# A change to a kernel

A Trainium2 kernel in Tile for eight cores. Each change is traced through the code before it is run; then its result is given, and at the end why.

## The inputs

From the reference program:

~~~python
kernel_name = 'mk_prb_d1_jaxref_r4_78d7f6'
_drawn_inputs = setup_float32
def setup_float32(seed: int=0):
    np.random.seed(seed)
    _w = jnp.asarray
    def _L0_attn_setup():
        import jax, jax.numpy as jnp
        import numpy as np
        D_MODEL = 256
        D_STATE = 16
        D_CONV = 4
        EXPAND = 2
        D_INNER = D_MODEL * EXPAND
        B_SZ = 2
        SEQ = 1024
        key = jax.random.key(0)
        ks = jax.random.split(key, 11)
        rn = lambda i, shape, scale=1.0: jax.random.normal(ks[i], shape, jnp.float32) * scale
        return {'x': rn(0, (B_SZ, SEQ, D_MODEL)), 'W_in': rn(1, (D_MODEL, D_INNER), D_MODEL ** (-0.5)), 'b_in': rn(2, (D_INNER,), 0.01), 'conv_w': rn(3, (D_INNER, 1, D_CONV), 0.1), 'conv_b': rn(4, (D_INNER,), 0.01), 'A': rn(5, (D_STATE, D_STATE), 0.1), 'Bp': rn(6, (D_STATE,)), 'Cp': rn(7, (D_STATE,)), 'Dp': rn(8, (1,)), 'W_out': rn(9, (D_INNER, D_MODEL), D_INNER ** (-0.5)), 'b_out': rn(10, (D_MODEL,), 0.01)}
    _L0_attn_in = _L0_attn_setup()
    def _L0_ffn_setup():
        import jax, jax.numpy as jnp
        import numpy as np
        NUM_HEADS = 16
        TOP_K = 2
        key = jax.random.key(0)
        ks = jax.random.split(key, 5)
        B, S, D, E = (4, 512, 256, 8)
        scale = 0.02
        return {'x': jax.random.normal(ks[0], (B, S, D), dtype=jnp.float32), 'W_qkv': jax.random.normal(ks[1], (D, 3 * D), dtype=jnp.float32) * scale, 'b_qkv': jnp.zeros((3 * D,), dtype=jnp.float32), 'W_gate': jax.random.normal(ks[2], (D, E), dtype=jnp.float32) * scale, 'b_gate': jnp.zeros((E,), dtype=jnp.float32), 'W_experts': jax.random.normal(ks[3], (E, D, D), dtype=jnp.float32) * scale, 'b_experts': jnp.zeros((E, D), dtype=jnp.float32)}
    _L0_ffn_in = _L0_ffn_setup()
    _d = {'L0_attn_x': _L0_attn_in['x'], 'L0_attn_W_in': _L0_attn_in['W_in'], 'L0_attn_b_in': _L0_attn_in['b_in'], 'L0_attn_conv_w': _L0_attn_in['conv_w'], 'L0_attn_conv_b': _L0_attn_in['conv_b'], 'L0_attn_A': _L0_attn_in['A'], 'L0_attn_Bp': _L0_attn_in['Bp'], 'L0_attn_Cp': _L0_attn_in['Cp'], 'L0_attn_Dp': _L0_attn_in['Dp'], 'L0_attn_W_out': _L0_attn_in['W_out'], 'L0_attn_b_out': _L0_attn_in['b_out'], 'L0_ffn_W_qkv': _L0_ffn_in['W_qkv'], 'L0_ffn_b_qkv': _L0_ffn_in['b_qkv'], 'L0_ffn_W_gate': _L0_ffn_in['W_gate'], 'L0_ffn_b_gate': _L0_ffn_in['b_gate'], 'L0_ffn_W_experts': _L0_ffn_in['W_experts'], 'L0_ffn_b_experts': _L0_ffn_in['b_experts']}
    _x0 = _d['L0_attn_x']
    _d['L0_attn_x'] = jax.random.normal(jax.random.fold_in(jax.random.key(0), 1), (8, 512, 256), dtype=_x0.dtype)
    del _x0
    return _d
def setup_float32(seed=0):
    import zlib
    import numpy as np
    out = dict(_drawn_inputs(seed))
    spreads = {'L0_ffn_b_qkv': (0.0, 0.1),
     'L0_ffn_b_gate': (0.0, 0.273),
     'L0_ffn_b_experts': (0.0, 0.361)}
    factors = {'L0_attn_b_in': 8.0, 'L0_attn_b_out': 6.082, 'L0_ffn_W_qkv': 4.433}
    for name, (base, spread) in spreads.items():
        noise = np.random.default_rng([zlib.crc32(name.encode()), seed]).standard_normal(out[name].shape)
        drawn = base * np.exp(spread * noise) if base else spread * noise
        out[name] = jnp.asarray(drawn.astype(out[name].dtype))
    for name, factor in factors.items():
        out[name] = (out[name] * factor).astype(out[name].dtype)
    return out
def setup_inputs():
    return {k: jnp.asarray(v).astype(jnp.bfloat16) for k, v in setup_float32(0).items()}
~~~

## The kernel

This version passes the check below. Lines that stand in the diff are not repeated here, as marked.

~~~python
import concourse.bass as bass
import concourse.tile as tile
from concourse import mybir
from concourse.libnrt import PhysicalAddress, get_dma_mask_from_physical, logical_to_physical_core_id
BF = mybir.dt.bfloat16
F32 = mybir.dt.float32
ALU = mybir.AluOpType
AF = mybir.ActivationFunctionType
AX = mybir.AxisListType
ENG = mybir.EngineType
ALL = ("core_a", "core_b", "hbm")
def input_shard_spec():
    return {"L0_attn_x": (ALL, None, None)}
def kernel(tc: tile.TileContext, ins: dict, outs: list) -> None:
    nc = tc.nc
    with (
        tc.sbuf_pool(name="const", bufs=1) as cp,
        tc.sbuf_pool(name="work", bufs=2) as wp,
        tc.sbuf_pool(name="pt", bufs=14) as ptp,
# ... lines 20 to 26 stand in the diff
    ts = bass.ts
    with tc.collective(replica_groups=[list(range(8))], shared_outs=[e[:] for e in every], sems=4) as cc:
        for arm in tc.SwitchCoreId([ENG.Pool, ENG.SP], n=128):
            rank = arm.logical % 8
            base = arm.logical - rank
            dst = PhysicalAddress.from_phys(logical_to_physical_core_id(base))
            if rank == 0:
                cc.wait_entry_barrier(synchronizes=[e[:] for e in every])
                total = 0
                for r in range(1, 8):
                    m = get_dma_mask_from_physical(logical_to_physical_core_id(base + r), dst.phys)
                    total += bin(m).count("1")
                for s in range(4):
                    nc.sync.dma_start(out=out[0, ts(s, 128), :], in_=o_sb[s][:])
                    cc.wait_inc(cc.sems[s], total, acquire=[every[s][:]])
                    nc.sync.dma_start(out=out[1:8, ts(s, 128), :].rearrange("r p d -> p r d"), in_=every[s][:])
            else:
                mask = get_dma_mask_from_physical(int(arm) % 128, dst.phys)
# ... lines 45 to 50 stand in the diff
    kp = nc.dram_tensor("kp_scratch", [1, 640], BF)
    cd = nc.dram_tensor("c_scratch", [32, 128], BF)
    x = ins["L0_attn_x"]
    x_sb = cp.tile([128, 4, 256], BF, name="x_sb")
    xv = x[0, :, :].rearrange("(s p) d -> p s d", p=128)
    nc.sync.dma_start(out=x_sb[:, 0:2, :], in_=xv[:, 0:2, :])
    nc.scalar.dma_start(out=x_sb[:, 2:4, :], in_=xv[:, 2:4, :])
    a_bf = cp.tile([16, 32], BF, name="a_bf")
    A = ins["L0_attn_A"]
    nc.scalar.dma_start(out=a_bf[:, 0:16], in_=A[:, :])
    nc.scalar.dma_start(out=a_bf[:, 16:32], in_=A[:, :].rearrange("i j -> j i"))
    wqkv = cp.tile([128, 2, 768], BF, name="wqkv")
    wv = ins["L0_ffn_W_qkv"][:, :].rearrange("(c p) n -> p c n", p=128)
    nc.sync.dma_start(out=wqkv[:, :, 0:512], in_=wv[:, :, 0:512])
    bq_bf = cp.tile([128, 6], BF, name="bq_bf")
    nc.sync.dma_start(out=bq_bf[:], in_=ins["L0_ffn_b_qkv"][:].rearrange("(c p) -> p c", p=128))
    bc_bf = cp.tile([16, 2], BF, name="bc_bf")
    nc.sync.dma_start(out=bc_bf[:, 0:1], in_=ins["L0_attn_Bp"][:].unsqueeze(1))
    nc.sync.dma_start(out=bc_bf[:, 1:2], in_=ins["L0_attn_Cp"][:].unsqueeze(1))
    nc.sync.dma_start(out=wqkv[:, :, 512:768], in_=wv[:, :, 512:768])
    wones = cp.tile([128, 512], BF, name="wones")
    V.memset(wones[:], 1.0)
    ones = wones[:, 0:128]
    dum = cp.tile([128, 1], F32, name="dum")
    V.memset(dum[:], 0.0)
    zk = cp.tile([1, 128], BF, name="zk")
    V.memset(zk[:], 0.0)
    eps = cp.tile([128, 1], F32, name="eps")
    V.memset(eps[:], 1e-5)
    S.activation(out=dum[:], in_=dum[:], func=AF.Sqrt)
    ident = cp.tile([128, 128], BF, name="ident")
    P.affine_select(out=ident[:], in_=ones, pattern=[[-1, 128]], base=0, channel_multiplier=1,
                    compare_op=ALU.is_equal, fill=0.0)
    wg = cp.tile([128, 2, 8], BF, name="wg")
    P.dma_start(out=wg[:], in_=ins["L0_ffn_W_gate"][:, :].rearrange("(c p) n -> p c n", p=128))
    bg = cp.tile([128, 8], BF, name="bg")
    P.dma_start(out=bg[:], in_=ins["L0_ffn_b_gate"][:].unsqueeze(0).broadcast_to([128, 8]))
    ones_f = cp.tile([128, 4, 2], F32, name="ones_f")
    P.memset(ones_f[:], 1.0)
    blk = cp.tile([128, 4, 2], F32, name="blk")
    P.affine_select(out=blk[:], in_=ones_f[:], pattern=[[-32, 4], [-16, 2]], base=0, channel_multiplier=1,
                    compare_op=ALU.is_ge, fill=0.0)
    P.affine_select(out=blk[:], in_=blk[:], pattern=[[32, 4], [16, 2]], base=15, channel_multiplier=-1,
                    compare_op=ALU.is_ge, fill=0.0)
    vext = cp.tile([128, 4, 16, 17], BF, name="vext")
    P.memset(vext[:, :, :, 16:17], 1.0)
    S0 = cp.tile([16, 32], F32, name="S0")
    X = cp.tile([16, 16], F32, name="Xall")
    Y = cp.tile([16, 32], F32, name="Yall")
    P.tensor_copy(out=X[:, 0:1], in_=bc_bf[:, 0:1])
    P.tensor_copy(out=Y[:, 0:1], in_=bc_bf[:, 1:2])
    nc.sync.dma_start(out=kp[0:1, 0:128], in_=zk[:])
    d_bf = cp.tile([1, 1], BF, name="d_bf")
    nc.sync.dma_start(out=d_bf[:], in_=ins["L0_attn_Dp"][:].unsqueeze(1))
    cw_bf = cp.tile([128, 4, 4], BF, name="cw_bf")
    nc.sync.dma_start(out=cw_bf[:], in_=ins["L0_attn_conv_w"][:, 0, :].rearrange("(c p) j -> p c j", p=128))
    cb_bf = cp.tile([128, 4, 2], BF, name="cb_bf")
    nc.sync.dma_start(out=cb_bf[:, :, 0], in_=ins["L0_attn_conv_b"][:].rearrange("(c p) -> p c", p=128))
    nc.sync.dma_start(out=cb_bf[:, :, 1], in_=ins["L0_attn_b_in"][:].rearrange("(c p) -> p c", p=128))
    win = cp.tile([128, 2, 512], BF, name="win")
    nc.sync.dma_start(out=win[:], in_=ins["L0_attn_W_in"][:, :].rearrange("(c p) n -> p c n", p=128))
    wex = cp.tile([128, 8, 2, 256], BF, name="wex")
    for e2 in range(2):
# ... lines 114 to 144 stand in the diff
    rstd = cp.tile([128, 4], F32, name="rstd")
    xn = cp.tile([128, 4, 256], BF, name="xn")
    xnT = cp.tile([128, 2, 512], BF, name="xnT")
    for h in range(2):
        for s in (2 * h, 2 * h + 1):
            V.bn_stats(out=st6[:, s, :], in_=x_sb[:, s, :])
        for s in (2 * h, 2 * h + 1):
            V.bn_aggr(out=mv[:, s, :], in_=st6[:, s, :])
        S.activation(out=rstd[:, ts(h, 2)], in_=mv[:, ts(h, 2), 1], func=AF.Sqrt, bias=eps[:])
    S.activation(out=dum[:], in_=dum[:], func=AF.Exp)
    S.activation(out=S0[:], in_=a_bf[:], func=AF.Tanh)
    for h in range(2):
        V.reciprocal(out=rstd[:, ts(h, 2)], in_=rstd[:, ts(h, 2)])
        for s in (2 * h, 2 * h + 1):
            V.tensor_scalar(out=xn[:, s, :], in0=x_sb[:, s, :], scalar1=mv[:, s, 0:1], scalar2=rstd[:, s:s + 1],
                            op0=ALU.subtract, op1=ALU.mult)
    for h in range(2):
        tp = scp.tile([128, 2, 2, 128], BF, name="tp", tag="sc")
        for si in range(2):
            for c in range(2):
                T.transpose(out=tp[:, c, si, :], in_=xn[:, h * 2 + si, ts(c, 128)], identity=ident[:])
        dummy(2 - h)
        V.tensor_copy(out=xnT[:, :, ts(h, 256)], in_=tp[:].rearrange("p c s t -> p c (s t)"))
    mk = cp.tile([128, 2], F32, name="mk")
    bq = cp.tile([128, 6], F32, name="bq")
    V.tensor_reduce(out=mk[:], in_=blk[:].rearrange("p g e -> p e g"), axis=AX.X, op=ALU.add)
    V.tensor_copy(out=bq[:], in_=bq_bf[:])
# ... lines 172 to 220 stand in the diff
    gm = cp.tile([128, 4, 8], F32, name="gm")
    gi = cp.tile([128, 4, 8], mybir.dt.uint32, name="gi")
    gf = cp.tile([128, 4, 2], F32, name="gf")
    ge = cp.tile([128, 4, 8], F32, name="ge")
    sel = cp.tile([128, 4, 2, 8], F32, name="sel")
    gs = cp.tile([128, 4], F32, name="gs")
    cmb = cp.tile([128, 8, 4], BF, name="cmb")
    io_i = cp.tile([128, 8], mybir.dt.int32, name="io_i")
# ... lines 229 to 266 stand in the diff
    P.memset(upad[:, :, 0:8], 0.0)
    P.memset(brow[:], 0.0)
    P.memset(cT[:], 0.0)
    P.memset(cT[0:32, :], 1.0)
    jrev = cp.tile([128, 128], BF, name="jrev")
    P.affine_select(out=jrev[:], in_=ones, pattern=[[1, 128]], base=-127, channel_multiplier=1,
                    compare_op=ALU.is_equal, fill=0.0)
    nc.sync.dma_start(out=brow[0:8, :], in_=ins["L0_ffn_b_experts"][:, :])
    nc.sync.dma_start(out=brow[8:9, :], in_=ins["L0_attn_b_out"][:].unsqueeze(0))
    nc.sync.dma_start(out=brow[9:10, :], in_=ins["L0_ffn_b_qkv"][512:768].unsqueeze(0))
    cw = cp.tile([128, 4, 4], F32, name="cw")
# ... lines 278 to 424 stand in the diff
~~~

## The check

Each version is built for the chip and then run in the instruction-level simulator with its race detector on. The run must end, and the outputs must be finite and agree with the reference within bounds. A version can fail by a data race, a semaphore race, a deadlock, NaN or inf, wrong values, a read of memory that it has not written, or a refusal by the build. The simulator fills memory that was never written with NaN and refuses most reads of bytes that still belong to an earlier tile. Tile gives a tile its slot at its first write; tiles of one tag take their slots in the order in which the code first writes them, while other ready work may be reordered; a deadlock over slots is found when the kernel is built.

## Change 1, to the kernel above

~~~diff
--- before.py
+++ after.py
@@ -20,7 +20,7 @@
         tc.psum_pool(name="sc", bufs=5) as scp,
         tc.psum_pool(name="mm", bufs=1) as mmp,
     ):
-        if True:
+        with tc.manual_schedule(engines={ENG.PE, ENG.Activation, ENG.DVE, ENG.Pool, ENG.SP}):
             o_sb, every = _body(tc, nc, ins, cp, wp, ptp, scp, mmp)
             _gather(tc, nc, outs[0], o_sb, every)
 def _gather(tc, nc, out, o_sb, every):
@@ -45,6 +45,50 @@
                 for s in range(4):
                     cc.remote_dma(every[s][:, rank - 1, :], o_sb[s][:], remote_sem=cc.sems[s],
                                   pid=dst.pnc, routing_id=dst.rid, dma_engine_mask=mask)
+POOL_CONV = (0,)
+class _Stage:
+    def __init__(self, name, engs, fn, deps, alloc, free, prio, bonus, lag):
+        self.name, self.engs, self.fn, self.deps = name, engs, fn, deps
+        self.alloc, self.free, self.prio, self.bonus, self.lag = alloc, free, prio, bonus, lag
+    def run(self):
+        self.fn(self.eng, self.bank)
+def _order(stages, clock, banks):
+    clock, banks = dict(clock), dict(banks)
+    lat = 0.12
+    done, order, todo = {}, [], list(stages)
+    holder = {h: b for b, h in banks.items() if isinstance(h, str)}
+    while todo:
+        best = None
+        for t in todo:
+            if any(d not in done for d in t.deps):
+                continue
+            bank, ready = None, 0.0
+            if t.alloc:
+                free = [(at, b) for b, at in banks.items() if not isinstance(at, str)]
+                if not free:
+                    continue
+                ready, bank = min(free)
+            for eng, cost in t.engs.items():
+                at = max([clock[eng], ready] + [done[d][0] + (lat if done[d][1] != eng else 0.06) for d in t.deps])
+                key = (at - t.bonus + (cost if len(t.engs) > 1 else 0.0) * 0.5, t.prio)
+                if at <= clock[eng] + t.bonus:
+                    key = (clock[eng], t.prio)
+                if best is None or key < best[0]:
+                    best = (key, t, eng, cost, at, bank)
+        _, t, eng, cost, at, bank = best
+        t.eng, t.bank = eng, bank
+        end = at + cost
+        clock[eng] = end
+        done[t.name] = (end + t.lag, eng)
+        if t.alloc:
+            holder[t.alloc] = bank
+            banks[bank] = t.alloc
+        if t.free:
+            banks[holder.pop(t.free)] = end + lat
+        t.at = at
+        order.append(t)
+        todo.remove(t)
+    return order
 def _body(tc, nc, ins, cp, wp, ptp, scp, mmp):
     ts = bass.ts
     V, P, S, T = nc.vector, nc.gpsimd, nc.scalar, nc.tensor
@@ -114,31 +158,12 @@
         nc.sync.dma_start(out=wex[:, ts(e2, 4), :, :],
                           in_=ins["L0_ffn_W_experts"][ts(e2, 4), :, :].rearrange("e (c p) n -> p e c n", p=128))
     wout = cp.tile([128, 4, 256], BF, name="wout")
-    def general(shape, dt=F32, tag="gen"):
-        return mmp.tile(shape, dt, name=tag, tag=tag)
-    warm = general([128, 512], tag="acc")
+    def general(shape, dt=F32, bank=0):
+        return mmp.tile(shape, dt, name=f"b{bank}", tag=f"b{bank}")
+    warm = general([128, 512], bank=2)
     def dummy(n):
         for _ in range(n):
             T.matmul(warm[:, 0:256], lhsT=ones, rhs=wones[:, 0:256], start=True, stop=True)
-    st = {"S": S0}
-    def chain(step, tag="acc"):
-        small = general([16, 64], tag=tag)
-        sc_ = st["S"]
-        PW, PT = sc_[:, 0:16], sc_[:, 16:32]
-        if step < 8:
-            T.matmul(small[:, 0:16], lhsT=PT, rhs=PW, start=True, stop=True)
-            T.matmul(small[:, 16:32], lhsT=PW, rhs=PT, start=True, stop=True)
-        n = 2 ** step if step < 4 else 2 ** (step - 4)
-        if step < 4:
-            T.matmul(small[:, 32:32 + n], lhsT=PT, rhs=X[:, 0:n], start=True, stop=True)
-        else:
-            T.matmul(small[:, 32:32 + n], lhsT=PW, rhs=Y[:, 0:n], start=True, stop=True)
-        if step < 8:
-            s2 = cp.tile([16, 32], F32, name=f"S{step + 1}")
-            V.tensor_copy(out=s2[:], in_=small[:, 0:32])
-            st["S"] = s2
-        dst = X if step < 4 else Y
-        V.tensor_copy(out=dst[:, n:2 * n], in_=small[:, 32:32 + n])
     dummy(18)
     st6 = cp.tile([128, 4, 6], F32, name="st6")
     mv = cp.tile([128, 4, 2], F32, name="mv")
@@ -172,49 +197,82 @@
     qT = [cp.tile([128, 512], BF, name=f"qT{m}") for m in range(2)]
     kT = [[cp.tile([128, 512], BF, name=f"kT{m}{e}") for e in range(2)] for m in range(2)]
     qk_ps = {}
-    def qk_mm(m):
-        ps = qk_ps[m] = (general([128, 512], tag="gen"), general([128, 512], tag="moe"))
+    def qk_mm(m, w, bank):
+        ps = qk_ps[m, w] = general([128, 512], bank=bank)
         for h in range(2):
-            for w in (1, 0):
-                for c in range(2):
-                    T.matmul(ps[w][:, ts(h, 256)], lhsT=wqkv[:, c, w * 256 + m * 128:w * 256 + (m + 1) * 128],
-                             rhs=xnT[:, c, ts(h, 256)], start=(c == 0), stop=(c == 1))
+            for c in range(2):
+                T.matmul(ps[:, ts(h, 256)], lhsT=wqkv[:, c, w * 256 + m * 128:w * 256 + (m + 1) * 128],
+                         rhs=xnT[:, c, ts(h, 256)], start=(c == 0), stop=(c == 1))
+    def bias_evac(eng, out, ps, bias):
+        if eng == "ACT":
+            S.activation(out=out, in_=ps, func=AF.Identity, bias=bias)
+        else:
+            V.tensor_scalar(out=out, in0=ps, scalar1=bias, scalar2=None, op0=ALU.add)
+    def q_evac(m, eng):
+        bias_evac(eng, qT[m][:], qk_ps[m, 0][:], bq[:, m:m + 1])
     def k_evac(m, e):
-        V.tensor_scalar(out=kT[m][e][:], in0=qk_ps[m][1][:], scalar1=bq[:, 2 + m:3 + m],
+        V.tensor_scalar(out=kT[m][e][:], in0=qk_ps[m, 1][:], scalar1=bq[:, 2 + m:3 + m],
                         scalar2=mk[:, e:e + 1], op0=ALU.add, op1=ALU.mult)
+    st = {"S": S0}
+    stages = []
+    def add(name, eng, cost, fn, deps=(), alloc=None, free=None, prio=50, bonus=0.0, lag=0.0):
+        stages.append(_Stage(name, eng if isinstance(eng, dict) else {eng: cost}, fn, tuple(deps), alloc, free, prio,
+                             bonus, lag))
     t_att = cp.tile([128, 4, 256], F32, name="t_att")
-    pts = {}
-    def batch(k):
+    pts, units, accs = {}, {}, {}
+    def scores(k):
         s, m, e = k // 4, (k // 2) % 2, k % 2
-        units = [scp.tile([128, 4, 128], F32, name="s_ps", tag="sc") for _ in range(4)]
+        for r in range(4):
+            units[k, r] = scp.tile([128, 4, 128], F32, name="s_ps", tag="sc")
         for kt in range(4):
             for r in range(4):
-                T.matmul(units[r][:, kt, :], lhsT=kT[m][e][32 * r:32 * r + 32, ts(kt, 128)],
+                T.matmul(units[k, r][:, kt, :], lhsT=kT[m][e][32 * r:32 * r + 32, ts(kt, 128)],
                          rhs=qT[m][32 * r:32 * r + 32, ts(s, 128)], start=True, stop=True)
+    def exps(k, r):
+        pt = pts[k, r] = ptp.tile([128, 4, 128], BF, name="pt")
+        S.activation(out=pt[:], in_=units.pop((k, r))[:], func=AF.Exp, scale=0.25)
+    def pv(i, e, bank):
+        m = i % 2
+        if e == 0:
+            accs[i] = general([128, 8, 17], bank=bank)
+        acc = accs[i]
         for r in range(4):
-            pt = ptp.tile([128, 4, 128], BF, name="pt")
-            S.activation(out=pt[:], in_=units[r][:], func=AF.Exp, scale=0.25)
-            pts[4 * k + r] = pt
-    def pv(i):
+            pt = pts.pop((2 * i + e, r))
+            hl = 2 * r + e
+            for kt in range(4):
+                T.matmul(acc[:, hl, :], lhsT=pt[:, kt, :], rhs=vext[:, kt, m * 8 + hl, :],
+                         start=(kt == 0), stop=(kt == 3))
+    def norm(i):
         s, m = i // 2, i % 2
-        acc = general([128, 8, 17], tag="acc")
-        for e in range(2):
-            for r in range(4):
-                pt = pts.pop(8 * i + 4 * e + r)
-                hl = 2 * r + e
-                for kt in range(4):
-                    T.matmul(acc[:, hl, :], lhsT=pt[:, kt, :], rhs=vext[:, kt, m * 8 + hl, :],
-                             start=(kt == 0), stop=(kt == 3))
+        acc = accs.pop(i)
         rc = wp.tile([128, 8], F32, name="rc")
         V.reciprocal(out=rc[:], in_=acc[:, :, 16])
         V.tensor_tensor(out=t_att[:, s, ts(m, 128)].rearrange("p (h d) -> p h d", d=16),
                         in0=acc[:, :, 0:16], in1=rc[:].unsqueeze(2).to_broadcast([128, 8, 16]), op=ALU.mult)
-    tasks = []
-    def task(cost, slot=0):
-        def deco(f):
-            tasks.append((cost, slot, f))
-            return f
-        return deco
+    add("k01", "DVE", 0.72, lambda e, b: k_evac(0, 1), free="k0", prio=5)
+    add("q1mm", "PE", 0.55, lambda e, b: qk_mm(1, 0, b), alloc="q1", prio=10)
+    add("k1mm", "PE", 0.55, lambda e, b: qk_mm(1, 1, b), alloc="k1", prio=10)
+    add("q1", {"ACT": 0.57, "DVE": 0.66}, 0, lambda e, b: q_evac(1, e), ["q1mm"], free="q1", prio=10)
+    add("k10", "DVE", 0.72, lambda e, b: k_evac(1, 0), ["k1mm"], prio=10)
+    add("k11", "DVE", 0.72, lambda e, b: k_evac(1, 1), ["k1mm", "k10"], free="k1", prio=20)
+    for k in range(16):
+        kk = ("", "k01", "k10", "k11")[k % 4]
+        deps = [kk] if kk else []
+        if (k // 2) % 2:
+            deps.append("q1")
+        if k:
+            deps.append(f"E{k - 1}.2")
+        if k == 0:
+            deps.append("start")
+        add(f"S{k}", "PE", 0.48, lambda e, b, k=k: scores(k), deps, prio=0, bonus=0.3)
+        for r in range(4):
+            add(f"E{k}.{r}", "ACT", 0.478, lambda e, b, k=k, r=r: exps(k, r), [f"S{k}"], prio=2, bonus=0.1)
+    for i in range(8):
+        for e_ in range(2):
+            deps = ["V0", "V1", f"E{2 * i + e_}.3"] + ([f"P{i}.0"] if e_ else [])
+            add(f"P{i}.{e_}", "PE", 0.43, lambda e, b, i=i, e_=e_: pv(i, e_, b), deps,
+                alloc=None if e_ else f"acc{i}", prio=40 if i < 7 else 3)
+        add(f"N{i}", "DVE", 0.35, lambda e, b, i=i: norm(i), [f"P{i}.1"], free=f"acc{i}", prio=8)
     cbc = cp.tile([128, 8, 512], BF, name="cbc")
     xc = [[cp.tile([128, 2, 256], BF, name=f"xc{h}{e}") for e in range(8)] for h in range(2)]
     g = cp.tile([128, 4, 8], F32, name="g")
@@ -229,38 +287,45 @@
     io_f = cp.tile([128, 8], F32, name="io_f")
     P.iota(io_i[:], pattern=[[1, 8]], base=0, channel_multiplier=0)
     P.tensor_copy(out=io_f[:], in_=io_i[:])
-    qk_mm(0)
-    S.activation(out=qT[0][:], in_=qk_ps[0][0][:], func=AF.Identity, bias=bq[:, 0:1])
-    k_evac(0, 0)
-    chain(0)
-    batch(0)
-    k_evac(0, 1)
-    lg = general([128, 4, 8])
-    for s in range(4):
-        for c in range(2):
-            T.matmul(lg[:, s, :], lhsT=xnT[:, c, ts(s, 128)], rhs=wg[:, c, :], start=(c == 0), stop=(c == 1))
-    V.tensor_tensor(out=g[:], in0=lg[:], in1=bg[:].unsqueeze(1).to_broadcast([128, 4, 8]), op=ALU.add)
-    chain(1)
-    for s in range(4):
-        V.max(out=gm[:, s, :], in_=g[:, s, :])
-    V.tensor_tensor(out=ge[:], in0=g[:], in1=gm[:, :, 0:1].to_broadcast([128, 4, 8]), op=ALU.subtract)
-    S.activation(out=ge[:], in_=ge[:], func=AF.Exp)
-    qk_mm(1)
-    chain(2)
-    S.activation(out=qT[1][:], in_=qk_ps[1][0][:], func=AF.Identity, bias=bq[:, 1:2])
-    k_evac(1, 0)
-    batch(1)
-    chain(3)
-    for s in range(4):
-        V.max_index(out=gi[:, s, :], in_max=gm[:, s, :], in_values=g[:, s, :])
-    V.tensor_copy(out=gf[:], in_=gi[:, :, 0:2])
-    V.tensor_tensor(out=sel[:], in0=gf[:].unsqueeze(3).to_broadcast([128, 4, 2, 8]),
-                    in1=io_f[:].unsqueeze(1).unsqueeze(1).to_broadcast([128, 4, 2, 8]), op=ALU.is_equal)
-    V.tensor_reduce(out=gs[:], in_=ge[:], axis=AX.X, op=ALU.add)
-    V.reciprocal(out=gs[:], in_=gs[:])
-    V.tensor_tensor(out=ge[:], in0=ge[:], in1=gs[:].unsqueeze(2).to_broadcast([128, 4, 8]), op=ALU.mult)
-    V.tensor_tensor(out=sel[:, :, 0, :], in0=sel[:, :, 0, :], in1=sel[:, :, 1, :], op=ALU.add)
-    V.tensor_tensor(out=cmb[:].rearrange("p e s -> p s e"), in0=ge[:], in1=sel[:, :, 0, :], op=ALU.mult)
+    def gate_mm(b):
+        lg = st["lg"] = general([128, 4, 8], bank=b)
+        for s in range(4):
+            for c in range(2):
+                T.matmul(lg[:, s, :], lhsT=xnT[:, c, ts(s, 128)], rhs=wg[:, c, :], start=(c == 0), stop=(c == 1))
+    def gate_max():
+        V.tensor_tensor(out=g[:], in0=st["lg"][:], in1=bg[:].unsqueeze(1).to_broadcast([128, 4, 8]), op=ALU.add)
+        for s in range(4):
+            V.max(out=gm[:, s, :], in_=g[:, s, :])
+        V.tensor_tensor(out=ge[:], in0=g[:], in1=gm[:, :, 0:1].to_broadcast([128, 4, 8]), op=ALU.subtract)
+    def gate_top2():
+        for s in range(4):
+            V.max_index(out=gi[:, s, :], in_max=gm[:, s, :], in_values=g[:, s, :])
+        V.tensor_copy(out=gf[:], in_=gi[:, :, 0:2])
+        V.tensor_tensor(out=sel[:], in0=gf[:].unsqueeze(3).to_broadcast([128, 4, 2, 8]),
+                        in1=io_f[:].unsqueeze(1).unsqueeze(1).to_broadcast([128, 4, 2, 8]), op=ALU.is_equal)
+        V.tensor_tensor(out=sel[:, :, 0, :], in0=sel[:, :, 0, :], in1=sel[:, :, 1, :], op=ALU.add)
+    def gate_comb():
+        V.tensor_reduce(out=gs[:], in_=ge[:], axis=AX.X, op=ALU.add)
+        V.reciprocal(out=gs[:], in_=gs[:])
+        V.tensor_tensor(out=ge[:], in0=ge[:], in1=gs[:].unsqueeze(2).to_broadcast([128, 4, 8]), op=ALU.mult)
+        V.tensor_tensor(out=cmb[:].rearrange("p e s -> p s e"), in0=ge[:], in1=sel[:, :, 0, :], op=ALU.mult)
+    def c_tr(b):
+        cps = st["cps"] = general([32, 128], BF, bank=b)
+        T.transpose(out=cps[:], in_=cmb[:].rearrange("p e s -> p (e s)"), identity=ident[:])
+    def c_out():
+        csb = cp.tile([32, 128], BF, name="csb")
+        V.tensor_copy(out=csb[:], in_=st["cps"][:])
+        nc.sync.dma_start(out=cd[:, :], in_=csb[:])
+        nc.sync.dma_start(out=cbc[:].rearrange("p e t -> p (e t)"),
+                          in_=cd[:, :].rearrange("r t -> (r t)").unsqueeze(0).broadcast_to([128, 4096]))
+        nc.sync.dma_start(out=cT[0:8, :], in_=cd[:, :].rearrange("(e s) t -> e (s t)", e=8))
+    add("lg", "PE", 0.35, lambda e, b: gate_mm(b), alloc="lg", prio=6)
+    add("gmax", "DVE", 0.75, lambda e, b: gate_max(), ["lg"], free="lg", prio=7)
+    add("gexp", "ACT", 0.12, lambda e, b: S.activation(out=ge[:], in_=ge[:], func=AF.Exp), ["gmax"], prio=1)
+    add("gtop", "DVE", 0.75, lambda e, b: gate_top2(), ["gmax"], prio=15)
+    add("gcmb", "DVE", 0.6, lambda e, b: gate_comb(), ["gtop", "gexp"], prio=15)
+    add("ctr", "PE", 0.15, lambda e, b: c_tr(b), ["gcmb"], alloc="cps", prio=4)
+    add("cout", "DVE", 0.15, lambda e, b: c_out(), ["ctr"], free="cps", prio=4, lag=7.5)
     brow = cp.tile([128, 256], BF, name="brow")
     cT = cp.tile([128, 512], BF, name="cT")
     upad = cp.tile([128, 4, 520], BF, name="upad")
@@ -278,147 +343,165 @@
     cb = cp.tile([128, 4, 2], F32, name="cb")
     V.tensor_copy(out=cb[:], in_=cb_bf[:])
     V.tensor_copy(out=cw[:], in_=cw_bf[:])
-    def c_task():
-        cps = general([32, 128], BF)
-        T.transpose(out=cps[:], in_=cmb[:].rearrange("p e s -> p (e s)"), identity=ident[:])
-        csb = cp.tile([32, 128], BF, name="csb")
-        V.tensor_copy(out=csb[:], in_=cps[:])
-        nc.sync.dma_start(out=cd[:, :], in_=csb[:])
-        nc.sync.dma_start(out=cbc[:].rearrange("p e t -> p (e t)"),
-                          in_=cd[:, :].rearrange("r t -> (r t)").unsqueeze(0).broadcast_to([128, 4096]))
-        nc.sync.dma_start(out=cT[0:8, :], in_=cd[:, :].rearrange("(e s) t -> e (s t)", e=8))
-        nc.sync.dma_start(out=wout[:], in_=ins["L0_attn_W_out"][:, :].rearrange("(c p) n -> p c n", p=128))
-    def v_task(s2):
-        ps = general([128, 2, 256], tag="moe")
+    def v_mm(s2, b):
+        ps = st["v", s2] = general([128, 2, 256], bank=b)
         for si in range(2):
             for c in range(2):
                 T.matmul(ps[:, si, :], lhsT=xnT[:, c, ts(s2 * 2 + si, 128)], rhs=wqkv[:, c, 512:768],
                          start=(c == 0), stop=(c == 1))
-        V.tensor_copy(out=vext[:, 2 * s2:2 * s2 + 2, :, 0:16], in_=ps[:].rearrange("p s (h d) -> p s h d", d=16))
+    def v_evac(s2):
+        V.tensor_copy(out=vext[:, 2 * s2:2 * s2 + 2, :, 0:16],
+                      in_=st["v", s2][:].rearrange("p s (h d) -> p s h d", d=16))
+    for s2 in range(2):
+        add(f"Vmm{s2}", "PE", 0.53, lambda e, b, s2=s2: v_mm(s2, b), alloc=f"V{s2}", prio=30)
+        add(f"V{s2}", "DVE", 0.6, lambda e, b, s2=s2: v_evac(s2), [f"Vmm{s2}"], free=f"V{s2}", prio=30)
+    def chain_mm(step, b):
+        ps = st["ch"] = general([16, 64], bank=b)
+        PW, PT = st["S"][:, 0:16], st["S"][:, 16:32]
+        if step < 8:
+            T.matmul(ps[:, 0:16], lhsT=PT, rhs=PW, start=True, stop=True)
+            T.matmul(ps[:, 16:32], lhsT=PW, rhs=PT, start=True, stop=True)
+        n = 2 ** (step % 4) if step < 8 else 16
+        if step < 4:
+            T.matmul(ps[:, 32:32 + n], lhsT=PT, rhs=X[:, 0:n], start=True, stop=True)
+        else:
+            T.matmul(ps[:, 32:32 + n], lhsT=PW, rhs=Y[:, 0:n], start=True, stop=True)
+    def chain_cp(step):
+        ps = st["ch"]
+        n = 2 ** (step % 4) if step < 8 else 16
+        if step < 8:
+            s2 = st["S"] = cp.tile([16, 32], F32, name=f"S{step + 1}")
+            V.tensor_copy(out=s2[:], in_=ps[:, 0:32])
+        dst = X if step < 4 else Y
+        V.tensor_copy(out=dst[:, n:2 * n], in_=ps[:, 32:32 + n])
+    def k_mm(b):
+        st["kps"] = general([32, 16], bank=b)
+        T.matmul(st["kps"][:], lhsT=Y[:], rhs=X[:], start=True, stop=True)
+    def k_out():
+        kf = cp.tile([32, 16], F32, name="kf")
+        V.tensor_copy(out=kf[:], in_=st["kps"][:])
+        V.tensor_tensor(out=kf[0:1, 0:1], in0=kf[0:1, 0:1], in1=d_bf[:], op=ALU.add)
+        kb = cp.tile([32, 16], BF, name="kb")
+        V.tensor_scalar(out=kb[:], in0=kf[:], scalar1=0.5, scalar2=None, op0=ALU.mult)
+        nc.scalar.dma_start(out=kp[0:1, 128:640].rearrange("a (j i) -> (a j) i", i=16), in_=kb[:])
+        hk = st["hk"] = cp.tile([128, 512], BF, name="hk")
+        src = kp[0:1, 0:512]
+        nc.sync.dma_start(out=hk[:], in_=bass.AP(tensor=src.tensor, offset=1, ap=[[1, 128], [1, 512]]))
+    for i in range(9):
+        add(f"cm{i}", "PE", 0.16, lambda e, b, i=i: chain_mm(i, b), [f"cc{i - 1}"] if i else ["start"], alloc=f"ch{i}",
+            prio=1, lag=0.1)
+        add(f"cc{i}", "DVE", 0.17, lambda e, b, i=i: chain_cp(i), [f"cm{i}"], free=f"ch{i}", prio=1)
+    add("km", "PE", 0.1, lambda e, b: k_mm(b), ["cc8"], alloc="km", prio=1, lag=0.1)
+    add("ko", "DVE", 0.35, lambda e, b: k_out(), ["km"], free="km", prio=1, lag=5.2)
+    G = cp.tile([128, 512], BF, name="G")
+    def g_mm(b):
+        st["g"] = general([128, 512], bank=b)
+        T.matmul(st["g"][:], lhsT=jrev[:], rhs=st["hk"][:], start=True, stop=True)
+    add("gm", "PE", 0.27, lambda e, b: g_mm(b), ["ko"], alloc="gm", prio=35)
+    add("G", "DVE", 0.6, lambda e, b: V.tensor_copy(out=G[:], in_=st["g"][:]), ["gm"], free="gm", prio=12)
     yc = {}
     vc = [cp.tile([128, 512], BF, name=f"vc{c}") for c in range(4)]
     vn = cp.tile([128, 4, 512], BF, name="vn")
-    def u_task(c):
-        ps = general([128, 512])
+    yT = [cp.tile([128, 512], BF, name=f"yT{c}") for c in range(4)]
+    def u_mm(c, b):
+        ps = st["u", c] = general([128, 512], bank=b)
         for k in range(2):
             T.matmul(ps[:], lhsT=win[:, k, ts(c, 128)], rhs=xnT[:, k, :], start=(k == 0), stop=(k == 1))
-        if c < 2:
-            S.activation(out=upad[:, c, 8:520], in_=ps[:], func=AF.Identity, bias=cb[:, c, 1:2])
+    def conv_v(c, j):
+        if j == 0:
+            yc[c] = cp.tile([128, 512], F32, name=f"yconv{c}")
+            V.tensor_scalar(out=yc[c][:], in0=upad[:, c, 5:517], scalar1=cw[:, c, 0:1], scalar2=cb[:, c, 0:1],
+                            op0=ALU.mult, op1=ALU.add)
         else:
-            V.tensor_scalar(out=upad[:, c, 8:520], in0=ps[:], scalar1=cb[:, c, 1:2], scalar2=None, op0=ALU.add)
-    def conv(c, eng, steps):
-        if 0 in steps:
-            yc[c] = wp.tile([128, 512], F32, name="yconv" if eng is V else "yconvp")
-        y = yc[c]
-        if 0 in steps:
-            eng.tensor_scalar(out=y[:], in0=upad[:, c, 5:517], scalar1=cw[:, c, 0:1], scalar2=cb[:, c, 0:1],
-                              op0=ALU.mult, op1=ALU.add)
-        for j in range(1, 4):
-            if j not in steps:
-                continue
-            if eng is P:
-                t = wp.tile([128, 512], F32, name="tconv")
-                P.tensor_scalar(out=t[:], in0=upad[:, c, 5 + j:517 + j], scalar1=cw[:, c, j:j + 1], scalar2=1.0,
-                                op0=ALU.mult, op1=ALU.mult)
-                P.tensor_tensor(out=y[:] if j < 3 else vc[c][:], in0=t[:], in1=y[:], op=ALU.add)
-                continue
-            eng.scalar_tensor_tensor(out=y[:] if j < 3 else vc[c][:], in0=upad[:, c, 5 + j:517 + j],
-                                   scalar=cw[:, c, j:j + 1], in1=y[:], op0=ALU.mult, op1=ALU.add)
-    def tr_task(c):
-        ps = general([128, 4, 128], BF)
+            V.scalar_tensor_tensor(out=yc[c][:] if j < 3 else vc[c][:], in0=upad[:, c, 5 + j:517 + j],
+                                   scalar=cw[:, c, j:j + 1], in1=yc[c][:], op0=ALU.mult, op1=ALU.add)
+    def conv_p(c, j):
+        if j == 0:
+            yc[c] = cp.tile([128, 512], F32, name=f"yconv{c}")
+            P.tensor_scalar(out=yc[c][:], in0=upad[:, c, 5:517], scalar1=cw[:, c, 0:1], scalar2=cb[:, c, 0:1],
+                            op0=ALU.mult, op1=ALU.add)
+        else:
+            t = wp.tile([128, 512], F32, name="tconv")
+            P.tensor_scalar(out=t[:], in0=upad[:, c, 5 + j:517 + j], scalar1=cw[:, c, j:j + 1], scalar2=1.0,
+                            op0=ALU.mult, op1=ALU.mult)
+            P.tensor_tensor(out=yc[c][:] if j < 3 else vc[c][:], in0=t[:], in1=yc[c][:], op=ALU.add)
+    def tr_mm(c, b):
+        ps = st["t", c] = general([128, 4, 128], BF, bank=b)
         for a in range(4):
             T.transpose(out=ps[:, a, :], in_=vc[c][:, ts(a, 128)], identity=ident[:])
-        V.tensor_copy(out=vn[:, :, ts(c, 128)], in_=ps[:])
-    G = cp.tile([128, 512], BF, name="G")
-    def kfin():
-        small = general([32, 16], tag="moe")
-        T.matmul(small[:], lhsT=Y[:], rhs=X[:], start=True, stop=True)
-        kf = cp.tile([32, 16], F32, name="kf")
-        V.tensor_copy(out=kf[:], in_=small[:])
-        V.tensor_tensor(out=kf[0:1, 0:1], in0=kf[0:1, 0:1], in1=d_bf[:], op=ALU.add)
-        kb = cp.tile([32, 16], BF, name="kb")
-        V.tensor_scalar(out=kb[:], in0=kf[:], scalar1=0.5, scalar2=None, op0=ALU.mult)
-        nc.sync.dma_start(out=kp[0:1, 128:640].rearrange("a (j i) -> (a j) i", i=16), in_=kb[:])
-        hk = cp.tile([128, 512], BF, name="hk")
-        src = kp[0:1, 0:512]
-        nc.sync.dma_start(out=hk[:], in_=bass.AP(tensor=src.tensor, offset=1, ap=[[1, 128], [1, 512]]))
-        st["hk"] = hk
-    def g_task():
-        gps = general([128, 512])
-        T.matmul(gps[:], lhsT=jrev[:], rhs=st["hk"][:], start=True, stop=True)
-        V.tensor_copy(out=G[:], in_=gps[:])
-    yT = [cp.tile([128, 512], BF, name=f"yT{c}") for c in range(4)]
-    def z_task(c):
-        ps = general([128, 512])
+    def z_mm(c, b):
+        ps = st["z", c] = general([128, 512], bank=b)
         for a in range(4):
             T.matmul(ps[:, 128 * a:512], lhsT=vn[:, a, ts(c, 128)], rhs=G[:, 0:512 - 128 * a],
                      start=(a == 0), stop=(a == 3), skip_group_check=True)
-        th = wp.tile([128, 512], F32, name="th")
-        S.activation(out=th[:], in_=ps[:], func=AF.Tanh)
-        V.scalar_tensor_tensor(out=yT[c][:], in0=th[:], scalar=1.0, in1=ps[:], op0=ALU.add, op1=ALU.mult)
+    def z_tanh(c):
+        th = st["th", c] = wp.tile([128, 512], F32, name="th")
+        S.activation(out=th[:], in_=st["z", c][:], func=AF.Tanh)
+    for c in range(4):
+        pool = c in POOL_CONV
+        add(f"um{c}", "PE", 0.53, lambda e, b, c=c: u_mm(c, b), alloc=f"u{c}", prio=16 + c)
+        add(f"u{c}", {"ACT": 0.62, "DVE": 0.66}, 0,
+            lambda e, b, c=c: bias_evac(e, upad[:, c, 8:520], st["u", c][:], cb[:, c, 1:2]), [f"um{c}"],
+            free=f"u{c}", prio=16 + c)
+        for j in range(4):
+            deps = [f"u{c}"] if j == 0 else [f"cv{c}.{j - 1}"]
+            if pool:
+                add(f"cv{c}.{j}", "POOL", 0.75 if j == 0 else 2.0, lambda e, b, c=c, j=j: conv_p(c, j), deps, prio=10 + c)
+            else:
+                add(f"cv{c}.{j}", "DVE", 0.46 if j == 0 else 0.67, lambda e, b, c=c, j=j: conv_v(c, j), deps, prio=20 + c)
+        add(f"tm{c}", "PE", 0.28, lambda e, b, c=c: tr_mm(c, b), [f"cv{c}.3"], alloc=f"t{c}", prio=32)
+        add(f"t{c}", "DVE", 0.33, lambda e, b, c=c: V.tensor_copy(out=vn[:, :, ts(c, 128)], in_=st["t", c][:]),
+            [f"tm{c}"], free=f"t{c}", prio=9)
+        add(f"zm{c}", "PE", 0.66, lambda e, b, c=c: z_mm(c, b), [f"t{c}", "G"], alloc=f"z{c}", prio=34)
+        add(f"th{c}", "ACT", 0.478, lambda e, b, c=c: z_tanh(c), [f"zm{c}"], prio=1)
+        add(f"y{c}", "DVE", 0.6, lambda e, b, c=c: V.scalar_tensor_tensor(
+            out=yT[c][:], in0=st["th", c][:], scalar=1.0, in1=st["z", c][:], op0=ALU.add, op1=ALU.mult), [f"th{c}"],
+            free=f"z{c}", prio=9)
     base = [cp.tile([128, 256], F32, name=f"base{s}") for s in range(4)]
+    o_sb = [cp.tile([128, 256], BF, name=f"o_sb{s}") for s in range(4)]
+    every = [cp.tile([128, 7, 256], BF, name=f"every{s}") for s in range(4)]
     def moe_mul(h, e, eng):
-        eng.tensor_tensor(out=xc[h][e][:], in0=xnT[:, :, ts(h, 256)],
-                          in1=cbc[:, e, ts(h, 256)].unsqueeze(1).to_broadcast([128, 2, 256]), op=ALU.mult)
-    mo = {}
-    def moe_mm(s, part, last):
-        if part == 0:
-            mo[s] = general([128, 256], tag="moe")
-        half = mo[s][:]
+        (V if eng == "DVE" else P).tensor_tensor(
+            out=xc[h][e][:], in0=xnT[:, :, ts(h, 256)],
+            in1=cbc[:, e, ts(h, 256)].unsqueeze(1).to_broadcast([128, 2, 256]), op=ALU.mult)
+    def moe_mm(s, part, b):
         h, si = s // 2, s % 2
         if part == 0:
-            T.matmul(half, lhsT=cT[:, ts(s, 128)], rhs=brow[:], start=True, stop=False, skip_group_check=True)
+            st["m", s] = general([128, 256], bank=b)
+        ps = st["m", s]
         for e in range(4 * part, 4 * part + 4):
             for c in range(2):
-                T.matmul(half, lhsT=xc[h][e][:, c, ts(si, 128)], rhs=wex[:, e, c, :], start=False,
-                         stop=(last and e == 7 and c == 1), skip_group_check=True)
-        if last and part == 1:
-            V.tensor_tensor(out=base[s][:], in0=half, in1=x_sb[:, s, :], op=ALU.add)
-    def wout_mm(s, accumulate):
-        half = (mo[s] if accumulate else general([128, 256], tag="moe"))[:]
+                T.matmul(ps[:], lhsT=xc[h][e][:, c, ts(si, 128)], rhs=wex[:, e, c, :],
+                         start=(e == 0 and c == 0), stop=False)
+        if part == 1:
+            T.matmul(ps[:], lhsT=cT[:, ts(s, 128)], rhs=brow[:], start=False, stop=True)
+    def wout_mm(s, b):
+        ps = st["w", s] = general([128, 256], bank=b)
         for c in range(4):
-            T.matmul(half, lhsT=yT[c][:, ts(s, 128)], rhs=wout[:, c, :], start=(c == 0 and not accumulate),
-                     stop=(c == 3), skip_group_check=True)
-        V.tensor_tensor(out=base[s][:], in0=half, in1=x_sb[:, s, :] if accumulate else base[s][:], op=ALU.add)
-    o_sb = [cp.tile([128, 256], BF, name=f"o_sb{s}") for s in range(4)]
-    every = [cp.tile([128, 7, 256], BF, name=f"every{s}") for s in range(4)]
-    def final(s):
-        V.tensor_tensor(out=o_sb[s][:], in0=t_att[:, s, :], in1=base[s][:], op=ALU.add)
-    def muls(h, es, eng):
-        for e in es:
-            moe_mul(h, e, eng)
-    def seq(slot, *fs):
-        for f in fs:
-            task(0, slot)(f)
-    seq(1, lambda: chain(4), c_task, lambda: u_task(0), lambda: conv(0, P, range(4)), lambda: k_evac(1, 1),
-        lambda: chain(5))
-    seq(2, lambda: u_task(1), lambda: v_task(0), lambda: chain(6), lambda: conv(1, P, range(4)), lambda: v_task(1),
-        lambda: chain(7))
-    seq(3, lambda: u_task(2), lambda: chain(8, "moe"))
-    seq(4, kfin, lambda: u_task(3), lambda: conv(2, V, range(4)))
-    seq(5, lambda: conv(3, V, range(4)))
-    seq(6, lambda: tr_task(2), lambda: muls(0, range(8), V), g_task)
-    seq(7, lambda: moe_mm(0, 0, True), lambda: tr_task(3), lambda: tr_task(0))
-    seq(8, lambda: z_task(2), lambda: moe_mm(0, 1, True))
-    seq(9, lambda: muls(1, range(0, 8), P), lambda: tr_task(1), lambda: moe_mm(1, 0, True), lambda: z_task(3))
-    seq(10, lambda: z_task(0), lambda: moe_mm(1, 1, True))
-    seq(11, lambda: z_task(1), lambda: moe_mm(2, 0, False))
-    seq(12, lambda: moe_mm(2, 1, False), lambda: wout_mm(2, True), lambda: wout_mm(0, False))
-    seq(13, lambda: wout_mm(1, False), lambda: (final(0), final(1)), lambda: moe_mm(3, 0, False))
-    seq(14, lambda: moe_mm(3, 1, False), lambda: wout_mm(3, True))
-    run = 0
-    done_pv = 0
-    tasks.sort(key=lambda t: t[1])
-    for k in range(1, 16):
-        if k > 1:
-            batch(k)
-        if k >= 3 and k % 2 == 1:
-            pv(done_pv)
-            done_pv += 1
-        while run < len(tasks) and tasks[run][1] <= k:
-            tasks[run][2]()
-            run += 1
-    final(2)
-    pv(done_pv)
-    final(3)
+            T.matmul(ps[:], lhsT=yT[c][:, ts(s, 128)], rhs=wout[:, c, :], start=(c == 0), stop=(c == 3))
+    def accum(s, key, first):
+        V.tensor_tensor(out=base[s][:], in0=st[key, s][:], in1=x_sb[:, s, :] if first else base[s][:], op=ALU.add)
+    for h in range(2):
+        for e_ in range(8):
+            add(f"x{h}.{e_}", {"DVE": 0.335, "POOL": 1.107}, 0, lambda e, b, h=h, e_=e_: moe_mul(h, e_, e),
+                ["cout"], prio=25 + h)
+    for s in range(4):
+        h = s // 2
+        add(f"M{s}.0", "PE", 1.05, lambda e, b, s=s: moe_mm(s, 0, b), [f"x{h}.{i}" for i in range(4)], alloc=f"m{s}",
+            prio=60 + s)
+        add(f"M{s}.1", "PE", 1.18, lambda e, b, s=s: moe_mm(s, 1, b), [f"M{s}.0"] + [f"x{h}.{i}" for i in range(4, 8)],
+            prio=33)
+        add(f"B{s}", "DVE", 0.335, lambda e, b, s=s: accum(s, "m", True), [f"M{s}.1"], free=f"m{s}", prio=9)
+        add(f"W{s}", "PE", 0.53, lambda e, b, s=s: wout_mm(s, b), [f"B{s}"] + [f"y{c}" for c in range(4)], alloc=f"w{s}", prio=50)
+        add(f"A{s}", "DVE", 0.335, lambda e, b, s=s: accum(s, "w", False), [f"W{s}", f"B{s}"], free=f"w{s}", prio=9)
+        add(f"F{s}", "DVE", 0.335, lambda e, b, s=s: V.tensor_tensor(
+            out=o_sb[s][:], in0=t_att[:, s, :], in1=base[s][:], op=ALU.add), [f"A{s}", f"N{2 * s}", f"N{2 * s + 1}"], prio=14)
+    qk_mm(0, 1, 1)
+    qk_mm(0, 0, 0)
+    q_evac(0, "ACT")
+    k_evac(0, 0)
+    add("start", "PE", 0.0, lambda e, b: None, prio=0, lag=0.1)
+    for t in _order(stages, {"PE": 7.5, "ACT": 8.0, "DVE": 8.15, "POOL": 9.0}, {0: 8.0, 1: "k0", 2: 7.0}):
+        t.run()
+        print(f'{t.at:7.2f} {t.eng:5s} {t.name:8s} {t.prio} bank={t.bank if t.alloc else None}')
     return o_sb, every
~~~

### Trace

1. Hunks in order.
   - `_body` now runs under `tc.manual_schedule` for PE, Activation, DVE, Pool and SP.
   - `POOL_CONV`, `_Stage` and `_order` are new: a Python list scheduler with estimated clocks and three PSUM banks.
   - `general` moves from tags gen/moe/acc to `b0`..`b2`. `chain` goes.
   - `qk_mm`, scores, exps, pv and norm become stages. Tag `sc` (5 buffers) and `pt` (14 buffers) stay.
   - Gate, `c_out`, V, chain, `k_out`, conv, z, MoE and W_out become stages. `c_task` goes.
   - The tail runs the stages in `_order`'s sequence.

2. PSUM banks: `mmp` has bufs=1 and three tags, `scp` has five. If each tile fits one 2 KiB bank, the total is 3 + 5 = 8. `[128, 512]` F32 is 2048 bytes and `[128, 4, 128]` F32 is 2048 bytes. The Trainium skill's PSUM page gives 8 banks of 2 KiB per partition, so this fits. Initial state: bank 0 is q (free at 8.0), bank 1 is `"k0"`, freed by `k01`, and bank 2 is `warm`. `qk_mm(0, 1, 1)` and `qk_mm(0, 0, 0)` match it.

3. Do the accumulating groups clear each other? In `moe_mm` one group opens with `e == 0 and c == 0` and closes with the brow matmul. W_out now has a tile of its own, `w{s}`, closed inside one call. `z_mm` starts with a=0 over all 512 columns, then adds on the suffixes. These hold.

4. Who writes `wout`? The removed `c_task` held `nc.sync.dma_start(out=wout[:], in_=ins["L0_attn_W_out"]...)`. The new `c_out` has DMAs into `cd`, `cbc` and `cT[0:8]` only. No added line names `L0_attn_W_out`, and the printed setup leaves `wout = cp.tile(...)` bare. `wout_mm` still reads `rhs=wout[:, c, :]`. That is a read of a tile with no writer, met late, at stage `W0`.

5. Slots of `pt`: bufs=14. Each batch k allocates four, in `exps`. They are freed only after `pv`, whose stage `P0.0` needs `["V0", "V1", "E0.3"]`. `_order` models the three banks, but nothing in it counts `pt` slots. The question is whether E3.2, the 15th `pt`, comes before P0.0, and where S4 lies. Tracing `_order` by hand settles it.

6. First trips. PE starts at 7.5, ACT at 8.0, DVE at 8.15.
   - start 7.5; S0 at 7.66–8.14; cm0 at 8.14 (bank 2).
   - k01 on DVE 8.15–8.87, bank 1 free at 8.99. E0.0 at 8.26–8.74. lg at 8.30 (bank 0).
   - E0.1 at 8.74, cc0 at 8.87, q1mm at 8.99 (bank 1), gmax 9.04–9.79.
   - E0.2 ends at 9.69, so S1 runs at 9.81–10.29. E0.3 ends at 10.17.

7. Middle trips.
   - q1 goes to DVE at 9.79; gexp at 10.17; cm1 at 10.29; E1.0 at 10.41; gtop at 10.45.
   - k1mm at 10.45 (bank 0), um0 at 11.00 (bank 1), cc1 at 11.20, k10 11.37–12.09.
   - cm2 at 11.53, S2 at 12.21–12.69, cc2, then gcmb to 12.86; u0 on ACT at 12.33.
   - cm3 at 12.69, k11 to 13.58, ctr at 13.07, E2.0 at 12.95, E2.1 at 13.42.
   - um1 at 13.70, cout at 13.75, E2.2 13.90–14.38, S3 14.50–14.98.

8. The trip that matters.
   - E2.3 at 14.38; u1 on DVE 14.35–15.01; cm4 at 14.98; E3.0 15.10–15.58; cv1.0 at 15.07.
   - um2 at 15.14 and um3 at 15.67, both ahead of Vmm because prio 18 and 19 beat prio 30.
   - E3.1 15.58–16.06, E3.2 16.06–16.53.
   - cm5 on PE at 16.20–16.36. S4 depends on E3.2: at = 16.53 + 0.12 = 16.65, within 16.36 + 0.3, so its key is (16.36, 0) and it goes next.
   
   By then neither Vmm0 nor Vmm1 has been emitted, so P0.0 lies later than S4. The margin is large: before P0.0 can run, two Vmm stages and two DVE evacuations must still follow.

9. Emitted order: PE has S3, ..., cm5, S4, ..., Vmm0, Vmm1, ..., P0.0. ACT has E3.0, E3.1, E3.2.
   - `pt` slots: E0.0–E0.3, E1.0–E1.3, E2.0–E2.3, E3.0, E3.1 make 4+4+4+2 = 14.
   - P0.0 stands behind S4 on PE.
   - S4 first-writes four `sc` tiles. Batch 3 holds four of the five slots, so one is free and three more must come from E3.0, E3.1 and E3.2. In `scores` the r loop is inner, so the fourth tile is written at kt=0 already.
   
   Hence E3.2 waits for P0.0, P0.0 waits behind S4, and S4 waits for E3.2.

10. Could reordering break that circle? Independent ready work may be moved by Tile in ordinary scheduling, which would let Vmm and P0.0 pass a blocked S4. The new `tc.manual_schedule(engines={ENG.PE, ...})` names PE and Activation, and the change sorts the stages itself, so code order per engine is what it asks for. The old loop issued `pv(0)` at k=3 right after batch 3, with the same 14 buffers, but under Tile's own ordering. The Trainium skill's TensorE page says MATMULs start and complete in program order, with only LDWEIGHTS pulled ahead, so the array cannot pass S4 either.

11. Remaining places.
   - Chain: `cc{i}` sets `st["S"]` before cm(i+1), through deps. For step 8, n=16 uses PW of S8 and Y[:, 0:16]; columns 32:48 fit in 64.
   - `k_out` puts its kp store on the scalar queue and the load on sync. Both are DMAs under Tile's tracking of kp.
   - Pool touches only SBUF tiles in `conv_p` and `moe_mul`, which the skill's PSUM rule allows.
   - `th` has two buffers, and each is read by its own y stage.

12. Weighing. Two faults stand: the cycle among `pt`, `sc` and PE order, and the missing load of `wout`. The cycle is over slots, which the build looks for, and it arises in the fourth batch; the wout read only shows at W0, near the end. If the manual order holds as its name says, a deadlock should be reported first; otherwise the unwritten weight is expected to surface.

Verdict before the run: it deadlocks (chance of passing: 2 in 100).

### Result

The version deadlocked.

~~~text
concourse.bass_interp.DeadlockException: Deadlock detected!
Tile pt_529 (needed by I-530, InstActivation from kernel.py::233) is waiting for a slot of tag 'pt' (without tag= or offset=, a tile's tag is its name) of pool 'pt' (bufs=14); all of that tag's slots are held by pt_338, pt_349, pt_365, pt_387, pt_395, pt_409, pt_417, pt_424, pt_459, pt_465, pt_481, pt_503, pt_510, pt_520.
Tile s_ps_538 (needed by I-542, InstMatmult from kernel.py::229) is waiting for a slot of tag 'sc' of pool 'sc' (bufs=5); all of that tag's slots are held by s_ps_485, s_ps_486, s_ps_535, s_ps_536, s_ps_537.
If the tiles on a line above must be live at the same time, raise bufs= for their tag or give some of them another tag.
Core 0, ins I-543, InstMatmult from kernel.py::229 deadlocked waiting for instruction I-542, InstMatmult from kernel.py::229 to start in instruction I-543
Core 0, ins I-544, InstMatmult from kernel.py::229 deadlocked waiting for instruction I-543, InstMatmult from kernel.py::229 to start in instruction I-544
Core 0, ins I-549, InstMatmult from kernel.py::229 deadlocked waiting for instruction I-545, InstMatmult from kernels/tile_own_9
~~~

## Trying a fix

Step 9: pt_529 is E3.2's tile behind 14 held slots; s_ps_538 is S4's fourth, behind 535-537 and batch 3's 485 and 486. The repair must order P0.0 before E3.2, and likewise later. Step 4's missing `wout` load is mended too. The message's end is cut.

~~~diff
--- before.py
+++ after.py
@@ -159,4 +159,5 @@
                           in_=ins["L0_ffn_W_experts"][ts(e2, 4), :, :].rearrange("e (c p) n -> p e c n", p=128))
     wout = cp.tile([128, 4, 256], BF, name="wout")
+    nc.sync.dma_start(out=wout[:], in_=ins["L0_attn_W_out"][:, :].rearrange("(c p) n -> p c n", p=128))
     def general(shape, dt=F32, bank=0):
         return mmp.tile(shape, dt, name=f"b{bank}", tag=f"b{bank}")
@@ -267,5 +268,7 @@
         add(f"S{k}", "PE", 0.48, lambda e, b, k=k: scores(k), deps, prio=0, bonus=0.3)
         for r in range(4):
-            add(f"E{k}.{r}", "ACT", 0.478, lambda e, b, k=k, r=r: exps(k, r), [f"S{k}"], prio=2, bonus=0.1)
+            j = (4 * k + r - 14) // 4
+            add(f"E{k}.{r}", "ACT", 0.478, lambda e, b, k=k, r=r: exps(k, r),
+                [f"S{k}"] + ([f"P{j // 2}.{j % 2}"] if j >= 0 else []), prio=2, bonus=0.1)
     for i in range(8):
         for e_ in range(2):
~~~

Tile n of `pt` now follows the reader of batch (n - 14) // 4, so at most 13 earlier tiles are held. S4 follows E3.2, hence P0.0, and the accumulator banks stay releasable. `wout` gains its writer before any reader. The new order moves later stages; the remaining risk is `th`, whose two slots `_order` does not count: a third tanh ahead of the first y stage could close another circle. That looks unlikely. Chance of passing: 85 in 100.

The patched version passed the check.

The run confirms that the two hunks together pass; neither was tested alone, and the patched version was not run on a chip. The added stage dependencies cure the circle, since they put each batch's releasing matmuls before the exp that needs their slot. The exps may still be listed ahead of the value matmuls, but only as far as the 14 slots reach. The sentence before the run that the repair "must order P0.0 before E3.2" asks for more than the rule does. E3.2 runs on Activation and P0.0 on PE, so by the code it would be enough to put P0.0 before S4 on PE, as the old loop did; that order was not run here. A larger `bufs=` for `pt` is another place to mend. The feared circle over `th` did not appear.

## Why change 1 failed

The rule is Tile's slot rule: a tile takes its slot at its first write, which the check states, and holds it until all its accessors finish, for the `pt` and `sc` tiles here its readers last, which fits the message. An engine order fixed by hand must therefore put each releasing instruction before any on the same engine that waits, directly or through other tiles, for that slot. `_order` counted the three `b` banks but not `pt`; for `sc` only the dependency of `S{k}` on `E{k-1}.2` stood in. Before the change, `pv(0)` came right after `batch(3)`, with both `v_task` calls already issued, and before `batch(4)`.

On a chip. The build stops while the instructions are being ordered, so no program exists and nothing reaches a chip.

The trace in hindsight. Steps 5 to 9 decided it, and the message confirms their slot counts. The clock estimates of steps 6 to 8 served to find the order.

The result settles step 10's doubt whether reordering might break the circle: it did not.

Step 4's second fault, `wout` without a writer, was not reached in the failing run. The patched version loads `wout` in the setup, so no run shows what the missing load alone would have done.

To carry over. When a hand-made scheduler fixes engine order, count every pool's slots along that order, not only the banks the scheduler models: an instruction that releases a slot must not stand, on its own engine, behind one that waits for that slot, directly or through other tiles.
